# A change to a kernel

A Trainium2 kernel in raw Bass. Each change is traced through the code before it is run; then its result is given, and at the end why.

## The inputs

The reference program's inputs, by name, type and shape:

~~~text
x: float32 [4, 512, 512]
ctx_1024: float32 [4, 512, 256]
L0_xattn_Wq: float32 [512, 512]
L0_xattn_bq: float32 [512]
L0_xattn_Wk: float32 [256, 512]
L0_xattn_bk: float32 [512]
L0_xattn_Wv: float32 [256, 512]
L0_xattn_bv: float32 [512]
L0_xattn_Wkv_dca: float32 [256, 1024]
L0_xattn_bkv_dca: float32 [1024]
L0_xattn_qn_w: float32 [32]
L0_xattn_qn_b: float32 [32]
L0_xattn_kn_w: float32 [32]
L0_xattn_kn_b: float32 [32]
L0_xattn_kn_dca_w: float32 [32]
L0_xattn_kn_dca_b: float32 [32]
L0_xattn_Wo: float32 [512, 512]
L0_xattn_bo: float32 [512]
L0_ffn_Wr: float32 [512, 7]
L0_ffn_br: float32 [7]
L0_ffn_gate_bias: float32 [7]
L0_ffn_Wup: float32 [7, 512, 512]
L0_ffn_bup: float32 [7, 512]
L0_ffn_Wgate: float32 [7, 512, 512]
L0_ffn_bgate: float32 [7, 512]
L0_ffn_Wdown: float32 [7, 512, 512]
L0_ffn_bdown: float32 [7, 512]
L0_ffn_Wsu: float32 [512, 512]
L0_ffn_bsu: float32 [512]
L0_ffn_Wsg: float32 [512, 512]
L0_ffn_bsg: float32 [512]
L0_ffn_Wsd: float32 [512, 512]
L0_ffn_bsd: float32 [512]
~~~

## The kernel

This version passes the check below. Parts that the changes do not touch are left out, as marked.

~~~python
from contextlib import ExitStack
import numpy as np
import concourse.bass as bass
from concourse import mybir
F32 = mybir.dt.float32
F16 = mybir.dt.float16
BF16 = mybir.dt.bfloat16
I32 = mybir.dt.int32
U32 = mybir.dt.uint32
ALU = mybir.AluOpType
ACT = mybir.ActivationFunctionType
AX = mybir.AxisListType
ds = bass.ds
P = 128
B = 4
S = 512
D = 512
C = 256
H = 16
HD = D // H
NDCA = 16
NMAIN = S - NDCA
TB = S // P
NT = B * TB
KD = D // P
KC = C // P
CH = D // P
E = 7
NM = 3
TOP = 2
NBLK = (B * S * TOP + E * (P - 1)) // P
NSLOT = NBLK * P
NFIRST = 8
NBASE = 4
WS = 16.0
QS = 32.0
LN_EPS = 1e-5
HEAD_EPS = 1e-6
VSEG = 5
PAIR = 2
UNROLL = 4
E_EARLY = 2
# ... lines 43 to 48 stand in the diff
        return
    eng.wait_ge(sem, value)
class Map:
    def __init__(self, nc, base, limit):
        self.nc, self.at, self.limit = nc, base, limit
    def __call__(self, name, shape, dt):
        size = int(np.prod(shape[1:])) * (2 if dt in (F16, BF16) else 4)
        t = self.nc.alloc_sbuf_tensor_at(name, shape, dt, offset=self.at)
        self.at += -(-size // 32) * 32
        assert self.at <= self.limit, (name, self.at, self.limit)
        return t
def build(nc, t, out, upto=99, dbg=None):
    ctx = ExitStack()
    mine = []
    def sem(name):
        mine.append(nc.alloc_semaphore(name=name))
        return mine[-1]
    def end_stage():
        nc.clear_and_free_semaphores(mine)
        nc.all_engine_barrier()
        mine.clear()
    def dram(name, shape, dt):
        return nc.dram_tensor(name, shape, dt, kind="Internal").ap()
    with ctx:
        q_dram = dram("q_dram", (3, B * D, S), F16)
        k_dram = dram("k_dram", (3, B * D, S), F16)
        x1_dram = dram("x1_dram", (B * S, D), F32)
        xT_dram = dram("xT_dram", (P, B // 2 * KD * 2 * S), F16)
        xs_dram = dram("xs_dram", (NSLOT, D), F32)
        ys_dram = dram("ys_dram", (NSLOT, D), F32)
        W_BYTES = E * NM * 2 * KD * D * 2
        PER_E = W_BYTES // E
        w_exp = nc.alloc_sbuf_tensor_at("w_exp", [P, 2 * E, NM, 2, KD // 2, D], F16, offset=SBUF_LO)
        late_sb = Map(nc, SBUF_LO + 2 * PER_E, SBUF_LO + 3 * PER_E)
        xT_late = late_sb("xT_late", [P, B // 2, KD, 2, S], F16)
        of_first = late_sb("of_first", [P, NBASE, D], F32)
        LATE_AT = late_sb.at
        V_BYTES = B * H * VSEG * HD * 4
        O_BYTES = B * KD * 2 * S * 2
        CONST = 2848 + 256 + 2 * HD * 4 + 2 * 32
        const = Map(nc, SBUF_HI - CONST, SBUF_HI)
        ident = const("ident", [P, P], F32)
        ident_b = const("ident_b", [P, P], BF16)
        ones = const("ones", [P, 2, HD], F32)
        m_main = const("m_main", [P, 1], F32)
        m_dca = const("m_dca", [P, 1], F32)
        slot = const("slot", [P, TOP, NT], I32)
        prob = const("prob", [P, TOP, NT], F32)
        pmat = const("pmat", [P, NT, 3, E + 1], F32)
        blk_k = const("blk_k", [P, NBLK], I32)
        blk_w = const("blk_w", [P, NBLK], I32)
        ws_tile = const("ws_tile", [P, 1], F32)
        seen = const("seen", [P, 1], F32)
        b_up = const("b_up", [P, KD], F32)
        b_gate = const("b_gate", [P, KD], F32)
        AUX_AT = SBUF_HI - CONST - 4096
        bias = nc.alloc_sbuf_tensor_at("bias", [P, 2, D], F32, offset=AUX_AT)
        WO_AT = SBUF_HI - CONST - 2 * KD * D * 2
        wo = nc.alloc_sbuf_tensor_at("wo", [P, 2, KD, D], F16, offset=WO_AT)
        V_AT = (WO_AT - V_BYTES) // 32 * 32
        v_all = nc.alloc_sbuf_tensor_at("v_all", [P, VSEG, B * H, HD], F32, offset=V_AT)
        O_AT = V_AT - O_BYTES
        oT_all = nc.alloc_sbuf_tensor_at("oT_all", [P, B, KD, 2, S], F16, offset=O_AT)
        zero = nc.alloc_sbuf_tensor_at("zero", [P, D], F32, offset=O_AT + (B - 1) * KD * 2 * S * 2)
        half_sb = Map(nc, SBUF_LO, V_AT)
        q_st = half_sb("q_st", [P, 2, 2, CH, PAIR * P], F16)
        k_st = half_sb("k_st", [P, 2, 2, CH, PAIR * P], F16)
        HALVES_AT = half_sb.at
        STK_AT = SBUF_LO + E_EARLY * PER_E
        stk_sb = Map(nc, STK_AT, STK_AT + 2 * SLOTS * S * 2)
        q_stk = stk_sb("q_stk", [P, SLOTS, S], F16)
        k_stk = stk_sb("k_stk", [P, SLOTS, S], F16)
        A_RAW_AT = stk_sb.at
        a_raw = nc.alloc_sbuf_tensor_at("a_raw", [P, 2, D], F32, offset=A_RAW_AT)
        late_heads = Map(nc, O_AT + (B - 1) * KD * 2 * S * 2 + 2 * S * 2, O_AT + O_BYTES)
        q_hi = late_heads("q_hi", [P, 2, S], F16)
        k_hi = late_heads("k_hi", [P, 2, S], F16)
        nm = nc.alloc_sbuf_tensor_at("nm", [P, TB, HEAD_GROUP, HD], BF16, offset=O_AT - P * TB * 2)
        w_names = ("L0_ffn_Wup", "L0_ffn_Wgate", "L0_ffn_Wdown")
        s_dram = [t[n].rearrange("(k p) n -> p k n", p=P) for n in ("L0_ffn_Wsu", "L0_ffn_Wsg", "L0_ffn_Wsd")]
# ... lines 129 to 179 left out
def project(nc, t, sem, g_):
# ... lines 181 to 233 left out
    with ExitStack() as ps:
# ... lines 235 to 253 left out
        def store(sp, b, j):
# ... lines 255 to 257 left out
            slot = j // PAIR
            for buf, dst, hi, lo, done in ((q_st, q_dram, "q_h", "q_l", st_q), (k_st, k_dram, "k_h", "k_l", st_k)):
                sp.wait_ge(s[hi], g + 1)
                sp.wait_ge(s[lo], g + 1)
                for r, part in enumerate((0, 0, 1) if dst is q_dram else (0, 1, 0)):
                    d = dst[r, ds(b * D, D), slot * PAIR * P:(slot + 1) * PAIR * P]
                    sp.dma_start(d.rearrange("(c p) t -> p c t", p=P), buf[:, slot, part]).then_inc(done[slot], 16)
# ... lines 265 to 732 left out
def attend(nc, t, sem, g_):
# ... lines 734 to 751 left out
    names = """m_mm mrow t_mm exp sum_1 sums_mm d_mm v_mm dca_mm d_seen d_rec rec_main rec_dca o_main o_dca o_sum o_hi o_lo"""
# ... lines 753 to 757 left out
    with ExitStack() as ps:
# ... lines 759 to 765 left out
        def probs(n, k):
# ... lines 767 to 800 left out
        def _(pool):
# ... lines 802 to 804 left out
            def p_sums(w):
                at_least(pool, s["sums_mm"], (w - SUMS) // G + 1)
                pool.wait_ge(s["exp"], TB * w + 2)
                pool.tensor_tensor(p_sum[:, w % SUMS, :], probs(w, 0), probs(w, 1), ALU.add).then_inc(s["sum_1"], 1)
# ... lines 809 to 834 left out
        def _(act):
# ... lines 836 to 840 left out
            def exps(w, k):
# ... lines 842 to 848 left out
                act.activation(probs(w, k), psT[:, k % 2], ACT.Exp, scale=SCALE / (QS * QS)).then_inc(s["exp"], 1)
# ... lines 850 to 928 left out
        def _(pe):
# ... lines 930 to 943 left out
            def scores_t(w, k):
# ... lines 945 to 947 left out
                at_least(pe, s["exp"], TB * w + k - 1)
# ... lines 949 to 959 left out
            def third_sums(gr):
                pe.wait_ge(s["exp"], TB * (gr * G + G - 1) + 3)
                four(psX, lambda n: ones[:, 0, :], gr, lambda n: probs(n, 2), False, False)
            def last_sums(gr):
                pe.wait_ge(s["exp"], TB * (gr * G + G))
                four(psX, lambda n: ones[:, 1, :], gr, lambda n: probs(n, TB - 1), False, True).then_inc(s["d_mm"], 1)
            def values(gr, k):
                if k == 0:
                    at_least(pe, s["o_main"], gr)
                pe.wait_ge(s["exp"], TB * (gr * G + G - 1) + k + 1)
                four(psO, lambda n: v_all[:, k, n, :], gr, lambda n: probs(n, k), k == 0, k == TB - 1).then_inc(s["v_mm"], 1)
            def dca(gr):
                pe.wait_ge(s["d_seen"], gr + 1)
                four(psX, lambda n: v_all[:, TB, n, :], gr, lambda n: probs(n, TB - 1), True, True).then_inc(s["dca_mm"], 1)
# ... lines 974 to 983 left out
                    values(gr, 2)
                if h == 5:
                    dca(gr)
                if h == 6:
                    values(gr, 3)
            for p in range(PERIODS):
                for h in range(2 * TB):
                    if h == 1 and scored(p) and p:
                        scores(p, 1)
                    if h == 2 * TB - 1 and scored(p):
                        max_rows(p)
                    if h == 2 * TB - 1 and scored(p + 1):
                        scores(p + 1, 0)
                    if scored(p - 2):
                        chunk(p - 2, h)
                    if scored(p - 1):
                        scores_t(G * (p - 1) + h // 2, 2 * (h % 2))
                        scores_t(G * (p - 1) + h // 2, 2 * (h % 2) + 1)
                    if h == 2 and scored(p):
                        scores(p, 2)
                    if h == 2 and scored(p - 2):
                        third_sums(p - 2)
                    if h == 4 and scored(p):
                        scores(p, 3)
def output(nc, t, sem, g_):
    w_exp, ident, oT_all, wo, slot, prob, pmat, blk_k, blk_w, b_up, b_gate = (
        g_[k] for k in "w_exp ident oT_all wo slot prob pmat blk_k blk_w b_up b_gate".split())
    low = Map(nc, SBUF_LO + E_EARLY * g_["PER_E"], g_["O_AT"])
    xn2 = low("xn2", [P, NT, D], F32)
    XT_AT = low.at
    xT_all = low("xT_all", [P, B, KD, 2, S], F16)
    nT = low("nT", [P, KD, P], F32)
    logits = low("logits", [P, NT, E], F32)
    R = [P, NT, E]
    br = low("br", [P, E], F32)
    gb = low("gb", [P, E], F32)
    tri = low("tri", [P, P], F32)
    ones = low("ones_r", [P, P], F32)
    ramp_i = low("ramp_i", [P, E], I32)
    ramp = low("ramp", [P, E], F32)
    bidx_i = low("bidx_i", [P, NBLK], I32)
    bidx = low("bidx", [P, NBLK], F32)
    lg, bg, eq, cand, prod, member, within, tile_n, scan_a, scan_b, place = (
        low("r_" + n, R, F32) for n in "lg bg eq cand prod member within tile_n scan_a scan_b place".split())
    oh = [low(f"oh{k}", R, F32) for k in range(TOP)]
    top = low("top", [P, NT], F32)
    sel = low("sel_l", [P, TOP, NT], F32)
    mx = low("r_mx", [P, NT], F32)
    ex = low("r_ex", [P, TOP, NT], F32)
    den = low("r_den", [P, NT], F32)
    ph16 = low("ph16", [P, NT, E + 1], F16)
    cnt_i = low("cnt_i", [P, E], I32)
    nblk = low("nblk", [P, E], F32)
    cum_a = low("cum_a", [P, E], F32)
    cum_b = low("cum_b", [P, E], F32)
    base = low("base", [P, E], F32)
    slot_f = low("slot_f", [P, TOP, NT], F32)
    cmpb = low("cmpb", [P, NBLK, E - 1], F32)
    blk_f = low("blk_f", [P, NBLK], F32)
    wrap = low("wrap", [P, NBLK], F32)
    mid = Map(nc, g_["O_AT"], g_["V_AT"])
    XT = KD * 2 * S * 2
    again = [Map(nc, XT_AT + b * XT, XT_AT + (b + 1) * XT) for b in range(3)]
    u = [mid("f_u0", [P, KD, S], F32), again[0]("f_u1", [P, KD, S], F32)]
    uT = [mid("f_uT0", [P, KD, 2, S], F16), again[2]("f_uT1", [P, KD, 2, S], F16)]
    g = mid("f_g", [P, KD, S], F32)
    gT = [mid("f_gT0", [P, KD, 2, S], F16), again[1]("f_gT1", [P, KD, 2, S], F16)]
    sb = Map(nc, g_["V_AT"], g_["WO_AT"])
    wr = sb("wr", [P, KD, E], F32)
    bo = sb("bo", [P, D], F32)
    x_in = sb("o_x", [P, 3, D], F32)
    x1 = sb("o_x1", [P, 3, D], F32)
    x1_again = sb("o_x1_again", [P, 3, D], F32)
    y = sb("o_y", [P, 2, D], F32)
    st = sb("o_st", [P, 2, 6], F32)
    st_seen = sb("o_st_seen", [P, 1], F32)
    mv = sb("o_mv", [P, 2, 2], F32)
    ve = sb("o_ve", [P, 2, 1], F32)
    sd = sb("o_sd", [P, 2, 1], F32)
    rs = sb("o_rs", [P, 2, 1], F32)
    sqrt_first = sb("sqrt_first", [P, 1], F32)
    names = """r_loaded bo_copied br_loaded col_loaded xb_r y_mm x1_r stats aggr veps sd_r rs_r xn_r nT_t nT_c r_mm logit
        xT_h xT_l u_mm u_r u_h u_l g_mm silu g_r g_h g_l d_mm d_r
        const0 const1 iota member prefix exp_in exp slots probs scattered"""
    s = {n: sem("o_" + n) for n in names.split()}
    x_ld = [sem(f"o_x_loaded{k}") for k in range(3)]
    x1_st = [sem(f"o_x1_stored{k}") for k in range(3)]
    xT_st = [sem("o_xT_stored0"), sem("o_xT_stored1")]
    again_ld = [sem(f"o_x1_again_loaded{k}") for k in range(3)]
    y_st = [sem("o_y_stored0"), sem("o_y_stored1")]
    dve_step = sem("o_dve_step")
    ORDER = (("u", 0), ("u", 1), ("g", 0), ("g", 1), ("d", 0), ("d", 1))
    def over_tiles(x):
        return x.unsqueeze(1).broadcast_to(R)
    def over_experts(x):
        return x.unsqueeze(2).broadcast_to(R)
    with ExitStack() as ps:
        def bank(name):
            return ps.enter_context(nc.psum_tensor(name, [P, 512], F32))
        psY = [bank("o_psY0"), bank("o_psY1")]
        psN = [bank("o_psN0"), bank("o_psN1")]
        psE = [bank("o_psE0"), bank("o_psE1")]
        psR, psW = bank("o_psR"), bank("o_psW")
        ring = psE + psY + psN
        block = ps.enter_context(nc.Block())
        def nth_chunk(kind, grp, c):
            return KD * ORDER.index((kind, grp)) + c
        def chunk_bank(kind, grp, c):
            return ring[nth_chunk(kind, grp, c) % len(ring)]
        @block.sync
        def _(sp):
            x_rows = t["x"].rearrange("b s d -> (b s) d")
            def load(n):
                at_least(sp, s["x1_r"], n - 2)
                sp.dma_start(x_in[:, n % 3], x_rows[n * P:(n + 1) * P, :]).then_inc(x_ld[n % 3], 16)
            load(1)
            load(2)
            sp.dma_start(wr[:, :, :], t["L0_ffn_Wr"].rearrange("(k p) n -> p k n", p=P)).then_inc(s["r_loaded"], 16)
            sp.dma_start(br[:, :], t["L0_ffn_br"].partition_broadcast(P)).then_inc(s["br_loaded"], 16)
            sp.dma_start(gb[:, :], t["L0_ffn_gate_bias"].partition_broadcast(P)).then_inc(s["br_loaded"], 16)
            sp.dma_start(b_up[:, :], t["L0_ffn_bsu"].rearrange("(c p) -> p c", p=P), allow_slow_non_contiguous=True).then_inc(s["col_loaded"], 16)
            sp.dma_start(b_gate[:, :], t["L0_ffn_bsg"].rearrange("(c p) -> p c", p=P), allow_slow_non_contiguous=True).then_inc(s["col_loaded"], 16)
            for n in range(NT + 1):
                if n < NT:
                    sp.wait_ge(s["x1_r"], n + 1)
                    sp.dma_start(g_["x1_dram"][n * P:(n + 1) * P, :], x1[:, n % 3]).then_inc(x1_st[n % 3], 16)
                if n + 3 < NT:
                    load(n + 3)
            def again(m):
                sp.wait_ge(x1_st[m % 3], 16 * (m // 3 + 1))
                at_least(sp, s["d_r"], m - 2)
                sp.dma_start(x1_again[:, m % 3], g_["x1_dram"][m * P:(m + 1) * P, :]).then_inc(again_ld[m % 3], 16)
            for m in range(3):
                again(m)
            for b in range(B // 2, B):
                sp.wait_ge(s["xT_l"], TB * (b + 1))
                sp.dma_start(g_["xT_dram"][:, (b - B // 2) * KD * 2 * S:(b - B // 2 + 1) * KD * 2 * S],
                             xT_all[:, b, :, :, :].rearrange("p k x s -> p (k x s)")).then_inc(xT_st[b - B // 2], 16)
            for m in range(NFIRST):
                sp.wait_ge(s["d_r"], m + 1)
                sp.dma_start(g_["x1_dram"][m * P:(m + 1) * P, :], y[:, m % 2]).then_inc(y_st[m % 2], 16)
                if m + 3 < NFIRST:
                    again(m + 3)
            for k in range(3):
                sp.wait_ge(x1_st[k], 16 * ((NT - 1 - k) // 3 + 1))
            for q in xT_st:
                sp.wait_ge(q, 16)
            for q in y_st:
                sp.wait_ge(q, 8 * NFIRST)
        @block.gpsimd
        def _(pool):
            pool.wait_ge(g_["x0_loaded"], 16)
            pool.wait_ge(g_["bo_loaded"], 16)
            pool.tensor_tensor(x_in[:, 0], g_["a_raw"][:, 0, :], g_["a_raw"][:, 1, :], ALU.add).then_inc(s["xb_r"], 1)
            pool.memset(tri[:, :], 1.0).then_inc(s["const0"], 1)
            pool.memset(ones[:, :], 1.0).then_inc(s["const1"], 1)
            pool.iota(ramp_i[:, :], pattern=[[-1, E]], base=E, channel_multiplier=0).then_inc(s["iota"], 1)
            pool.iota(bidx_i[:, :], pattern=[[1, NBLK]], base=0, channel_multiplier=0).then_inc(s["iota"], 1)
            pool.wait_ge(s["const0"], 1)
            pool.affine_select(out=tri[:, :], in_=tri[:, :], compare_op=ALU.is_ge, fill=0.0, base=-1,
                               pattern=[[1, P]], channel_multiplier=-1).then_inc(s["const1"], 1)
            for n in range(1, NT):
                if n == 1:
                    pool.wait_ge(s["bo_copied"], 1)
                pool.wait_ge(x_ld[n % 3], 16 * (n // 3 + (n % 3 > 0)))
                pool.tensor_tensor(x_in[:, n % 3], x_in[:, n % 3], bo[:, :], ALU.add).then_inc(s["xb_r"], 1)
            pool.wait_ge(g_["xs_zeroed"], 16 * NBLK)
            pool.wait_ge(s["xn_r"], NT)
# ... lines 1152 to 1157 stand in the diff
        @block.scalar
        def _(act):
            act.wait_ge(g_["bo_loaded"], 16)
            act.activation(bo[:, :], g_["a_raw"][:, 1, :], ACT.Copy).then_inc(s["bo_copied"], 1)
            act.activation(sqrt_first[:, :], ident[:, 0:1], ACT.Sqrt)
            def turned(n):
                act.wait_ge(s["nT_t"], n + 1)
                at_least(act, s["r_mm"], n)
                act.activation(nT[:, :, :], psN[n % 2][:, :].rearrange("p (k n) -> p k n", n=P), ACT.Copy).then_inc(s["nT_c"], 1)
                act.activation(xT_all[:, n // TB, :, 0, n % TB * P:(n % TB + 1) * P], psN[n % 2][:, :].rearrange("p (k n) -> p k n", n=P),
                               ACT.Copy).then_inc(s["xT_h"], 1)
            for n in range(NT + 2):
                if n >= 2:
                    turned(n - 2)
                if n < NT:
                    act.wait_ge(s["veps"], n + 1)
                    act.activation(sd[:, n % 2], ve[:, n % 2], ACT.Sqrt).then_inc(s["sd_r"], 1)
            def up(grp, c):
                act.wait_ge(s["u_mm"], KD * grp + c + 1)
                if grp and c == 0:
                    act.wait_ge(xT_st[0], 16)
                act.activation(u[grp][:, c, :], chunk_bank("u", grp, c)[:, :], ACT.Identity, scale=1.0 / WS, bias=b_up[:, c:c + 1]).then_inc(s["u_r"], 1)
                act.wait_ge(s["u_r"], KD * grp + c + 1)
                act.activation(uT[grp][:, c, 0, :], u[grp][:, c, :], ACT.Copy).then_inc(s["u_h"], 1)
            def gate(grp, c):
                act.wait_ge(s["g_mm"], KD * grp + c + 1)
                at_least(act, s["g_l"], KD * (grp - 1) + c + 1)
                act.activation(g[:, c, :], chunk_bank("g", grp, c)[:, :], ACT.Silu, scale=1.0 / WS, bias=b_gate[:, c:c + 1]).then_inc(s["silu"], 1)
            def gated_hi(grp, c):
                act.wait_ge(s["g_r"], KD * grp + c + 1)
                act.activation(gT[grp][:, c, 0, :], g[:, c, :], ACT.Copy).then_inc(s["g_h"], 1)
            act.wait_ge(s["col_loaded"], 32)
            for c in range(KD):
                up(0, c)
            for c in range(KD):
                up(1, c)
            act.wait_ge(s["exp_in"], 1)
            act.activation(ex[:, :, :], sel[:, :, :], ACT.Exp).then_inc(s["exp"], 1)
            for grp in range(2):
                for c in range(KD):
                    gate(grp, c)
                    if c:
                        gated_hi(grp, c - 1)
                gated_hi(grp, KD - 1)
        @block.vector
        def _(dve):
            n_links = [0]
            def link(ins):
                n_links[0] += 1
                ins.then_inc(dve_step, 1)
                dve.wait_ge(dve_step, n_links[0])
            def norm(n):
                dve.wait_ge(s["sd_r"], n + 1)
                dve.reciprocal(rs[:, n % 2], sd[:, n % 2]).then_inc(s["rs_r"], 1)
                dve.wait_ge(s["rs_r"], n + 1)
                dve.tensor_scalar(xn2[:, n, :], x1[:, n % 3], mv[:, n % 2, 0:1], rs[:, n % 2],
                                  ALU.subtract, ALU.mult).then_inc(s["xn_r"], 1)
            def residual(n):
                dve.wait_ge(s["y_mm"], n + 1)
                dve.wait_ge(s["xb_r"], n + 1)
                at_least(dve, x1_st[n % 3], 16 * (n // 3))
                dve.scalar_tensor_tensor(x1[:, n % 3], psY[n % 2][:, :], 1.0 / WS, x_in[:, n % 3], ALU.mult, ALU.add).then_inc(s["x1_r"], 1)
                dve.wait_ge(s["x1_r"], n + 1)
                dve.bn_stats(st[:, n % 2], x1[:, n % 3]).then_inc(s["stats"], 1)
                dve.wait_ge(s["stats"], n + 1)
                dve.tensor_copy(st_seen[:, :], st[:, n % 2, 0:1])
                dve.bn_aggr(mv[:, n % 2], st[:, n % 2]).then_inc(s["aggr"], 1)
                dve.wait_ge(s["aggr"], n + 1)
                dve.tensor_scalar(ve[:, n % 2], mv[:, n % 2, 1:2], LN_EPS, None, ALU.add).then_inc(s["veps"], 1)
            def turned_low(n):
                dve.wait_ge(s["xT_h"], n + 1)
                at = slice(n % TB * P, (n % TB + 1) * P)
                dve.tensor_tensor(xT_all[:, n // TB, :, 1, at], psN[n % 2][:, :].rearrange("p (k n) -> p k n", n=P),
                                  xT_all[:, n // TB, :, 0, at], ALU.subtract).then_inc(s["xT_l"], 1)
            for n in range(NT + 2):
                if n == TB:
                    dve.wait_ge(s["iota"], 2)
                    link(dve.tensor_copy(ramp[:, :], ramp_i[:, :]))
                    link(dve.tensor_copy(bidx[:, :], bidx_i[:, :]))
                    dve.wait_ge(s["bo_copied"], 1)
                if 1 <= n <= NT:
                    norm(n - 1)
                if n < NT:
# ... lines 1241 to 1275 left out
            dve.tensor_tensor(member[:, :, :], oh[0][:, :, :], oh[1][:, :, :], ALU.add).then_inc(s["member"], 1)
            up_low(0, 2)
            for k in range(TOP):
# ... lines 1279 to 1281 left out
            for k in range(TOP):
                link(dve.tensor_tensor(sel[:, k, :], sel[:, k, :], mx[:, :], ALU.subtract))
            dve.tensor_copy(den[:, :], mx[:, :]).then_inc(s["exp_in"], 1)
# ... lines 1285 to 1288 left out
            dve.wait_ge(s["prefix"], 1)
# ... lines 1290 to 1312 left out
            link(dve.tensor_tensor(place[:, :, :], within[:, :, :], incl[:, :, :], ALU.add))
            link(dve.tensor_tensor(place[:, :, :], place[:, :, :], tile_n[:, :, :], ALU.subtract))
            link(dve.scalar_tensor_tensor(place[:, :, :], over_tiles(base[:, :]), float(P), place[:, :, :], ALU.mult, ALU.add))
            for k in range(TOP):
                link(dve.tensor_tensor(prod[:, :, :], place[:, :, :], oh[k][:, :, :], ALU.mult))
                link(dve.tensor_reduce(slot_f[:, k, :], prod[:, :, :], AX.X, ALU.add))
            dve.tensor_copy(slot[:, :, :], slot_f[:, :, :]).then_inc(s["slots"], 1)
# ... lines 1320 to 1333 left out
            dve.wait_ge(s["exp"], 1)
            link(dve.tensor_tensor(den[:, :], ex[:, 0, :], ex[:, 1, :], ALU.add))
            link(dve.reciprocal(den[:, :], den[:, :]))
            for k in range(TOP):
# ... lines 1338 to 1356 left out
        def _(pe):
            def turn(n):
# ... lines 1359 to 1361 left out
                for c in range(KD):
                    ins = pe.transpose(psN[n % 2][:, c * P:(c + 1) * P], xn2[:, n, c * P:(c + 1) * P], ident[:, :])
# ... lines 1364 to 1379 left out
            def free(kind, grp, c):
                q = nth_chunk(kind, grp, c)
                before = q - len(ring)
                if before >= 0:
                    what, of = ORDER[before // KD]
                    pe.wait_ge(s[{"u": "u_r", "g": "silu", "d": "d_r"}[what]], KD * of + before % KD + 1)
# ... lines 1386 to 1414 left out
            def prefix():
                pe.wait_ge(s["const1"], 2)
                pe.wait_ge(s["member"], 1)
                m = member[:, :, :].rearrange("p n e -> p (n e)")
                pe.matmul(psW[:, 0:NT * E], tri[:, :], m, start=True, stop=True)
                pe.matmul(psW[:, NT * E:2 * NT * E], ones[:, :], m, start=True, stop=True).then_inc(s["prefix"], 1)
# ... lines 1421 to 1437 left out
            prefix()
# ... lines 1439 to 1446 left out
def routed(nc, t, sem, g_):
# ... lines 1448 to 1481 left out
    with ExitStack() as ps:
# ... lines 1483 to 1599 left out
        def _(pe):
# ... lines 1601 to 1615 left out
            def place(n):
                return pe.value_load(blk_w[0:1, ds(n, 1)], min_val=0, max_val=E - 1)
            def step(n, j, i):
                if live(n, 0):
                    k, w = turn(n), place(n)
# ... lines 1621 to 1624 left out
                if live(n, 2):
                    w2 = place(n - 2)
# ... lines 1627 to 1635 left out
                    at_least(pe, s["uT_l"], n)
                    transposes(psUT, u[:, j], s["uT_t"])
                if live(n, 2):
                    product(psY, gT[:, j], w2, 2, range(KD // 2, KD)).then_inc(s["y_mm"], 1)
                if live(n, -1):
                    pe.wait_ge(x_ld[(j + 1) % 2], (i + 1 if j == 0 else i + 2) * 16)
                    at_least(pe, s["xT_l"], n + 1)
                    transposes(psX, x_in[:, (j + 1) % 2], s["xT_t"])
                if live(n, 0):
                    pe.wait_ge(s["uT_l"], n + 1)
                    at_least(pe, s["g_in"], n)
                    product(psG, uT, w, 1).then_inc(s["g_mm"], 1)
            step(-1, 1, -1)
            run(pe, step)
def late(nc, t, sem, g_, out):
    w_exp, slot, prob, pmat, ident, xT, of, b_up, b_gate = (
        g_[k] for k in "w_exp slot prob pmat ident xT_late of_first b_up b_gate".split())
    GRP = (NT - NFIRST) // TB
    K3 = 3 * (E + 1)
    low = Map(nc, SBUF_LO, SBUF_LO + g_["PER_E"])
    yr0 = low("l_yr0", [P, 6, TOP, D], F32)
    sb = Map(nc, g_["LATE_AT"], g_["WO_AT"] + 2 * KD * D * 2)
    yr1 = sb("l_yr1", [P, NT - 6, TOP, D], F32)
    of_more = sb("l_of", [P, NT - NBASE, D], F32)
    u = sb("l_u", [P, GRP, KD, S], F32)
    uT = sb("l_uT", [P, GRP, KD, 2, S], F16)
    g = sb("l_g", [P, KD, S], F32)
    gT = sb("l_gT", [P, GRP, KD, 2, S], F16)
    bd_raw = sb("bd_raw", [K3, D], F32)
    bd_16 = sb("bd_16", [K3, D], F32)
    bd_hi = sb("bd_hi", [K3, D], F16)
    bd = sb("bd", [P, D], F16)
    low3 = sb("low3", [K3, 1], F32)
    pT = sb("pT", [P, NT, P], F16)
    names = """u_mm u_r u_h u_l g_mm silu g_r g_h g_l d_mm d_r
        d_loaded low3 zero3 bd0 bd1 pT_t pT_c acc0 acc1 p_mm p_r stored"""
    s = {n: sem("l_" + n) for n in names.split()}
    ready = [sem(f"l_gathered{m}") for m in range(NT // 2)]
    base_ld = [sem(f"l_base_loaded{q}") for q in range(NT // NBASE - 1)]
    ORDER = (("u", 0), ("u", 1), ("g", 0), ("g", 1), ("d", 0), ("d", 1))
    def yr(m, k):
        return yr0[:, m, k, :] if m < 6 else yr1[:, m - 6, k, :]
    def row(m):
        return of[:, m, :] if m < NBASE else of_more[:, m - NBASE, :]
    with ExitStack() as ps:
        def bank(name):
            return ps.enter_context(nc.psum_tensor("l_" + name, [P, 512], F32))
        ring = [bank(f"ps{k}") for k in range(6)]
        psP = [bank("psP0"), bank("psP1")]
        block = ps.enter_context(nc.Block())
        def nth_chunk(kind, grp, c):
            return KD * ORDER.index((kind, grp)) + c
        def chunk_bank(kind, grp, c):
            return ring[nth_chunk(kind, grp, c) % len(ring)]
        def rows_of(dr, m):
            return dr[m * P:(m + 1) * P, :]
        @block.sync
        def _(sp):
            for q in range(1, NT // NBASE):
                sp.dma_start(of_more[:, (q - 1) * NBASE:q * NBASE, :],
                             g_["x1_dram"][q * NBASE * P:(q + 1) * NBASE * P, :].rearrange("(n p) d -> p n d", p=P)).then_inc(base_ld[q - 1], 16)
            out_rows = out.rearrange("b s d -> (b s) d")
            def store(m):
                if m < NFIRST:
                    sp.wait_ge(s["p_r"], m + 1)
                else:
                    sp.wait_ge(s["d_r"], m - NFIRST + 1)
                sp.dma_start(rows_of(out_rows, m), row(m)).then_inc(s["stored"], 16)
            for m in range(TB):
                store(m)
            for j in range(TB):
                store(TB + j)
                store(NFIRST + j)
            for j in range(TB):
                store(NFIRST + TB + j)
            sp.wait_ge(s["stored"], 16 * NT)
        @block.gpsimd
        def _(pool):
            pool.memset(low3[:, :], -1.0).then_inc(s["low3"], 1)
            pool.wait_ge(s["low3"], 1)
# ... lines 1716 to 1724 stand in the diff
                act.dma_start(bd_raw[r * (E + 1):r * (E + 1) + E, :], t["L0_ffn_bdown"]).then_inc(s["d_loaded"], 16)
                act.dma_start(bd_raw[r * (E + 1) + E:(r + 1) * (E + 1), :],
                              t["L0_ffn_bsd"].rearrange("(o n) -> o n", o=1)).then_inc(s["d_loaded"], 16)
            def up(grp, c):
                act.wait_ge(s["u_mm"], KD * grp + c + 1)
                act.activation(u[:, grp, c, :], chunk_bank("u", grp, c)[:, :], ACT.Identity, scale=1.0 / WS, bias=b_up[:, c:c + 1]).then_inc(s["u_r"], 1)
                act.wait_ge(s["u_r"], KD * grp + c + 1)
                act.activation(uT[:, grp, c, 0, :], u[:, grp, c, :], ACT.Copy).then_inc(s["u_h"], 1)
            def gate(grp, c):
                act.wait_ge(s["g_mm"], KD * grp + c + 1)
                at_least(act, s["g_l"], KD * (grp - 1) + c + 1)
                act.activation(g[:, c, :], chunk_bank("g", grp, c)[:, :], ACT.Silu, scale=1.0 / WS, bias=b_gate[:, c:c + 1]).then_inc(s["silu"], 1)
            def gated_hi(grp, c):
                act.wait_ge(s["g_r"], KD * grp + c + 1)
                act.activation(gT[:, grp, c, 0, :], g[:, c, :], ACT.Copy).then_inc(s["g_h"], 1)
            def turned_probs(q):
                act.wait_ge(s["pT_t"], q + 1)
                if q == 0:
                    act.wait_ge(s["zero3"], 2)
                act.activation(pT[0:K3, 4 * q:4 * q + 4, :].rearrange("p n t -> p (n t)"), psP[q % 2][0:K3, :], ACT.Copy).then_inc(s["pT_c"], 1)
            up(0, 0)
            up(0, 1)
            up(0, 2)
            act.wait_ge(s["d_loaded"], 16 * 6)
            act.activation(bd_hi[:, :], bd_raw[:, :], ACT.Copy, scale=WS).then_inc(s["bd0"], 1)
            act.activation(bd_16[:, :], bd_raw[:, :], ACT.Copy, scale=WS).then_inc(s["bd0"], 1)
            up(0, 3)
            turned_probs(0)
            turned_probs(1)
            up(1, 0)
            up(1, 1)
            turned_probs(2)
            turned_probs(3)
            up(1, 2)
            up(1, 3)
            for grp in range(GRP):
                for c in range(KD):
                    gate(grp, c)
                    if c:
                        gated_hi(grp, c - 1)
                gated_hi(grp, KD - 1)
        @block.vector
        def _(dve):
            def up_low(grp, c):
                dve.wait_ge(s["u_h"], KD * grp + c + 1)
                dve.tensor_tensor(uT[:, grp, c, 1, :], u[:, grp, c, :], uT[:, grp, c, 0, :], ALU.subtract).then_inc(s["u_l"], 1)
            def gated(grp, c):
                dve.wait_ge(s["silu"], KD * grp + c + 1)
                dve.tensor_tensor(g[:, c, :], g[:, c, :], u[:, grp, c, :], ALU.mult).then_inc(s["g_r"], 1)
            def gated_low(grp, c):
# ... lines 1775 to 1781 stand in the diff
                    dve.scalar_tensor_tensor(row(m), yr(m, k), prob[:, k, m:m + 1], row(m), ALU.mult, ALU.add).then_inc(s[done], 1)
                    dve.wait_ge(s[done], m + 1)
            def total(m, src, done):
                dve.scalar_tensor_tensor(row(m), src[:, :], 1.0 / WS, row(m), ALU.mult, ALU.add).then_inc(done, 1)
            def first_total(m):
                dve.wait_ge(s["p_mm"], m + 1)
                total(m, psP[m % 2], s["p_r"])
            def down(grp, j):
                dve.wait_ge(s["d_mm"], TB * grp + j + 1)
                total(NFIRST + TB * grp + j, chunk_bank("d", grp, j), s["d_r"])
            dve.memset(bd[:, :], 0.0).then_inc(s["zero3"], 1)
            dve.memset(pT[:, :, :], 0.0).then_inc(s["zero3"], 1)
            for c in range(KD):
                up_low(0, c)
            dve.wait_ge(s["bd0"], 2)
            dve.wait_ge(s["low3"], 2)
            dve.wait_ge(s["zero3"], 2)
            dve.scalar_tensor_tensor(bd[0:K3, :], bd_hi[:, :], low3[:, :], bd_16[:, :], ALU.mult, ALU.add).then_inc(s["bd1"], 1)
            for c in range(KD):
                up_low(1, c)
                gathered(c)
            for c in range(KD):
                gated(0, c)
                if c:
                    gated_low(0, c - 1)
                gathered(TB + c)
            gated_low(0, KD - 1)
            for c in range(KD):
                gated(1, c)
                if c:
                    gated_low(1, c - 1)
                first_total(c)
            gated_low(1, KD - 1)
            for j in range(TB):
                gathered(NFIRST + j)
                first_total(TB + j)
                down(0, j)
            for j in range(TB):
                gathered(NFIRST + TB + j)
                down(1, j)
        @block.tensor
        def _(pe):
            def free(kind, grp, c):
                before = nth_chunk(kind, grp, c) - len(ring)
                if before >= 0:
                    what, of_grp = ORDER[before // KD]
                    pe.wait_ge(s[{"u": "u_r", "g": "silu", "d": "d_r"}[what]], KD * of_grp + before % KD + 1)
            def weight(m, y, q):
                return w_exp[:, 2 + q // 2, m, y, q % 2, :]
            def product(dst, terms):
                for i, (a, b) in enumerate(terms):
                    ins = pe.matmul(dst[:, :], a, b, start=(i == 0), stop=(i == len(terms) - 1))
                return ins
            def up(grp, c):
                free("u", grp, c)
                at = slice(c * P, (c + 1) * P)
                product(chunk_bank("u", grp, c), [(weight(0, y, q)[:, at], xT[:, grp, q, x, :]) for q in range(KD)
                                                  for x, y in ((0, 0), (1, 0), (0, 1))]).then_inc(s["u_mm"], 1)
            def gate(grp, c):
                free("g", grp, c)
                pe.wait_ge(s["u_l"], KD * grp + KD)
                at = slice(c * P, (c + 1) * P)
                product(chunk_bank("g", grp, c), [(weight(1, y, q)[:, at], uT[:, grp, q, x, :]) for q in range(KD)
                                                  for x, y in ((0, 0), (1, 0), (0, 1))]).then_inc(s["g_mm"], 1)
            def down(grp, j):
                free("d", grp, j)
                pe.wait_ge(s["g_l"], KD * grp + KD)
                at = slice(j * P, (j + 1) * P)
                product(chunk_bank("d", grp, j), [(pT[:, NFIRST + TB * grp + j, :], bd[:, :])] + [
                    (gT[:, grp, q, x, at], weight(2, y, q)) for q in range(KD)
                    for x, y in ((0, 0), (1, 0), (0, 1))]).then_inc(s["d_mm"], 1)
            def turn_probs(q):
                at_least(pe, s["pT_c"], q - 1)
                for c in range(4):
                    ins = pe.transpose(psP[q % 2][0:K3, c * P:(c + 1) * P], pmat[:, 4 * q + c, :, :].rearrange("p a e -> p (a e)"), ident[:, :])
                ins.then_inc(s["pT_t"], 1)
            def first_bias(m):
                if m == 0:
                    pe.wait_ge(s["pT_c"], NT // 4)
                    pe.wait_ge(s["bd1"], 1)
# ... lines 1862 to 1899 left out
~~~

## The check

Each version is built for the chip and then run in the instruction-level simulator with its race detector on. The run must end, and the outputs must be finite and agree with the reference within bounds. A version can fail by a data race, a semaphore race, a deadlock, NaN or inf, wrong values, a read of memory that it has not written, or a refusal by the build. The simulator fills memory that was never written with NaN and refuses most reads of bytes that still belong to an earlier tile.

## Change 1, to the kernel above

~~~diff
--- before.py
+++ after.py
@@ -43,6 +43,7 @@
 HEAD_GROUP = 4
 SLOTS = HEAD_GROUP
 MAX_EARLY = 2
+IN_FLIGHT = 4
 SBUF_LO, SBUF_HI = 16512, 229344
 def at_least(eng, sem, value):
     if isinstance(value, int) and value <= 0:
@@ -1152,6 +1153,7 @@
             pool.wait_ge(s["slots"], 1)
             for k in range(TOP):
                 for n in range(NT):
+                    at_least(pool, s["scattered"], 16 * (NT * k + n - IN_FLIGHT + 1))
                     pool.indirect_dma_start(g_["xs_dram"], bass.IndirectOffsetOnAxis(ap=slot[:, k, n:n + 1], axis=0),
                                             xn2[:, n, :], None).then_inc(s["scattered"], 16)
             pool.wait_ge(s["scattered"], 16 * TOP * NT)
@@ -1716,9 +1718,12 @@
             pool.affine_select(out=low3[:, :], in_=low3[:, :], compare_op=ALU.is_ge, fill=0.0, base=-2 * (E + 1),
                                pattern=[[0, 1]], channel_multiplier=1).then_inc(s["low3"], 1)
             for m in range(NT):
+                if m >= IN_FLIGHT // TOP:
+                    before = m - IN_FLIGHT // TOP
+                    pool.wait_ge(ready[before % len(ready)], 16 * TOP * (before // len(ready) + 1))
                 for k in range(TOP):
                     pool.indirect_dma_start(yr(m, k), None, g_["ys_dram"],
-                                            bass.IndirectOffsetOnAxis(ap=slot[:, k, m:m + 1], axis=0)).then_inc(ready[m // 2], 16)
+                                            bass.IndirectOffsetOnAxis(ap=slot[:, k, m:m + 1], axis=0)).then_inc(ready[m % len(ready)], 16)
         @block.scalar
         def _(act):
             for r in range(3):
@@ -1775,7 +1780,7 @@
                 dve.wait_ge(s["g_h"], KD * grp + c + 1)
                 dve.tensor_tensor(gT[:, grp, c, 1, :], g[:, c, :], gT[:, grp, c, 0, :], ALU.subtract).then_inc(s["g_l"], 1)
             def gathered(m):
-                dve.wait_ge(ready[m // 2], 16 * 2 * TOP)
+                dve.wait_ge(ready[m % len(ready)], 16 * TOP * (m // len(ready) + 1))
                 if m >= NBASE:
                     dve.wait_ge(base_ld[m // NBASE - 1], 16)
                 for k, done in enumerate(("acc0", "acc1")):
~~~

### Trace

1. The hunks in order:
 - Hunk 1 adds the module constant `IN_FLIGHT = 4`.
 - Hunk 2, `output`, Pool: adds `at_least(pool, s["scattered"], 16 * (NT * k + n - IN_FLIGHT + 1))` before each of 32 scatters from `xn2` to `xs_dram`.
 - Hunk 3, `late`, Pool: from m = 2 a wait on `ready[before % len(ready)]` precedes the two gathers into `yr(m, k)`; the increment moves from `ready[m // 2]` to `ready[m % len(ready)]`.
 - Hunk 4, `late`, Vector: `gathered(m)` waits on the same new index, for `16 * TOP * (m // len(ready) + 1)`.

2. Hunk 1. `IN_FLIGHT` sits at module level before every use, takes no memory and clashes with no printed name. It is a Python integer, so all thresholds are integers and `at_least` skips those at or below 0.

3. Hunk 2, the values. Let i = 16k + n, from 0 to 31. The threshold is 16(i - 3).
 - i = 0..3 gives at most 0, so there is no wait and scatters 0, 1, 2 and 3 are issued back to back.
 - i = 4 waits for 16, i = 5 for 32, i = 16 (k = 1, n = 0) for 208, and i = 31 for 448.
 - The closing `pool.wait_ge(s["scattered"], 16 * TOP * NT)` waits for 512.
Could a wait never be met? At i, i scatters have been issued, worth 16i, above 16(i - 3). No deadlock arises.

4. Hunk 2, which increments meet the wait? At i = 4 scatters 0 to 3 may all be in flight, and each does `.then_inc(s["scattered"], 16)` on the one semaphore. The Trainium skill's DMA page says that the 16 is made of +1 writes by SDMA engines that finish independently, and that with two DMAs in flight on one semaphore a wait for the first one's total can be filled by early completions of the next. It also says that DMAs through the same queue are not ordered in completion. So 16 can be reached by scatter 0, by scatter 1, or by a mixture such as 4 + 4 + 4 + 4 with none landed. The same holds at i = 16: 208 of the 256 issued, where any three scatters' worth may be outstanding.

5. Does another line order those increments? Between scatters 0 and 3 Pool has only `indirect_dma_start`; nothing waits between them. The earlier waits (`xs_zeroed`, `xn_r`, `slots`) all come before scatter 0. In the version before, the only printed wait on this semaphore was the total, 512, which every increment is needed to reach; the new thresholds are partial totals. That is a wait that different increments can meet.

6. Does that also damage data? The scatters read `xn2[:, n, :]` and `slot`, which the loop does not rewrite, and the wait for 512 still covers every landing. Routed slots come from a prefix count, so destination rows are meant to be distinct. The throttle guards no buffer, so the values are unharmed; the ambiguity is in the semaphore alone.

7. Hunk 3, Pool. `len(ready)` is NT // 2 = 8.
 - m = 0, 1: no wait; `ready[0]` and `ready[1]` each get 2 x 16 = 32.
 - m = 2: waits `ready[0]` >= 32. m = 3: waits `ready[1]` >= 32.
 - m = 8: before = 6, waits `ready[6]` >= 32, then increments `ready[0]`.
 - m = 10: before = 8, waits `ready[0]` >= 64. m = 15: before = 13, waits `ready[5]` >= 64.
Can m = 8 add to `ready[0]` while m = 0 is unfinished? Pool passed `ready[0]` >= 32 at m = 2, and only m = 0's two gathers could have made it. The second round therefore starts after the first is full, on every one of the eight semaphores. The gathers are properly separated, unlike the scatters.

8. Hunk 4, Vector. `gathered(0)` waits 32 on `ready[0]`, `gathered(7)` 32 on `ready[7]`, `gathered(8)` 64 on `ready[0]`, `gathered(15)` 64 on `ready[7]`. Each is the full count of that round, and later increments only raise the value. Pool waits for nothing from Vector here, so no cycle forms. Each `yr(m, k)` has its own bytes and gets no second gather, so the throttle adds no overwrite.

9. Weighing. The gather side closes through the Pool waits of step 7. The scatter side does not: from i = 4, certain in program order, Pool waits on a partial sum that four unordered DMAs feed. Step 6 leaves values sound, so the first fault is expected as a semaphore race at the wait for 16. The remaining doubt is whether the detector treats scatters of one Pool queue as completing in order, which the DMA page does not grant.

Verdict before the run: it fails with a semaphore race (chance of passing: 17 in 100).

### Result

The version failed with a semaphore race.

~~~text
SemaphoreRace: Pool (I-6480) waits for semaphore $176 o_scattered >= 16, which can be met by Pool (I-6468) (incremented it to 16) and also by Pool (I-6477) (incremented it to 64): on hardware the wait may pass after either.
~~~

## Trying a fix

Steps 4 and 5 found this fault: `o_scattered` >= 16 is scatter 4's wait, with scatters 0 to 3 outstanding. The message's two increments, to 16 (I-6468) and to 64 (I-6477), are unordered. A wait has to count every scatter issued so far.

~~~diff
--- before.py
+++ after.py
@@ -1154,5 +1154,6 @@
             for k in range(TOP):
                 for n in range(NT):
-                    at_least(pool, s["scattered"], 16 * (NT * k + n - IN_FLIGHT + 1))
+                    if n % IN_FLIGHT == 0:
+                        at_least(pool, s["scattered"], 16 * (NT * k + n))
                     pool.indirect_dma_start(g_["xs_dram"], bass.IndirectOffsetOnAxis(ap=slot[:, k, n:n + 1], axis=0),
                                             xn2[:, n, :], None).then_inc(s["scattered"], 16)
~~~

Pool now waits only for 64, 128 and so on to 448, each the full total of the scatters issued; later increments are ordered after the wait. At most four stay in flight, in groups instead of a sliding window, and the closing 512 is unchanged. No semaphore is added. The remaining risk is a hidden fault in the gathers, where each second round on `ready` follows a Pool wait for the first round's 32. Chance of passing: 90 in 100.

The patched version passed the check.

The run confirms that waiting for a whole group's total removes the race; the patched version was not run on a chip. It orders more than a limit of four needs: scatter 4 waits for scatters 0 to 3, not for scatter 0 alone, so the overlap across each group's border is given up. "A wait has to count every scatter issued so far" is too strong: one semaphore per slot would also do.

## Why change 1 failed

The deciding rule is on the Trainium skill's DMA page: completions of separate DMAs with no wait between them are unordered, and each 16 is made of engine-wise +1 writes. Where a wait counts DMA increments, an increment that it does not count is safe only when it is ordered after that wait or after the increments counted. Before the change, the one printed wait was for the full total, which leaves none uncounted.

On a chip the early wait could pass before the first scatter has landed, but it guards no bytes, so only the throttle would be looser than meant.

The trace in hindsight. Steps 4 and 5 decided it, and they hold.

The numbers hold on recount: 16(31 - 3) = 448, and at i = 16 the threshold 208 lies 48 below the 256 issued, three scatters.

Step 6's distinct destination rows rest partly on left-out routing lines. Step 9's doubt, whether the detector takes scatters on one Pool queue as completing in order, is settled by the message: it does not. The patched version keeps the gather hunks of steps 7 and 8 unchanged and passes, which agrees with their closing.

To carry over. When a change throttles DMAs with a wait on a running count, check whether more than one DMA still in flight increments that semaphore. A threshold below the total issued then names no particular DMA, unless the increments it leaves out are ordered after those it counts, as the second rounds on `ready` are; otherwise either wait for the full total issued so far, or give each in-flight slot its own semaphore.
